# A change to a kernel

A Trainium2 kernel in raw Bass. Each change is traced through the code before it is run; then its result is given, and at the end why.

## The inputs

From the reference program:

~~~python
kernel_name = 'mk_audio_tower_d1_tok_audfeat512_r4_936d05'
~~~

The reference program's inputs, by name, type and shape:

~~~text
x: float32 [64, 32, 250]
L0_tok_W_ve: float32 [128, 32]
L0_tok_b_ve: float32 [128]
L0_tok_W_lin: float32 [128, 128]
L0_tok_b_lin: float32 [128]
L0_attn_w_qkv: float32 [384, 128]
L0_attn_w_out: float32 [128, 128]
L0_attn_b_out: float32 [128]
L0_ffn_attn_w: float32 [128, 1]
L0_ffn_attn_b: float32 [1]
L0_ffn_gate_w: float32 [128, 8]
L0_ffn_gate_b: float32 [8]
L0_ffn_w1: float32 [8, 128, 512]
L0_ffn_b1: float32 [8, 512]
L0_ffn_w2: float32 [8, 512, 128]
L0_ffn_b2: float32 [8, 128]
~~~

## The kernel

This version passes the check below. Parts that the changes do not touch are left out, as marked.

~~~python
import math
from contextlib import ExitStack
import numpy as np
import concourse.bass as bass
from concourse import mybir
F32 = mybir.dt.float32
BF16 = mybir.dt.bfloat16
U32 = mybir.dt.uint32
ALU = mybir.AluOpType
ACT = mybir.ActivationFunctionType
AX_X = mybir.AxisListType.X
B, C, T = 64, 32, 250
D = 128
NH, HD = 8, 16
E, HID, TOPK = 8, 512, 2
P = 125
NT = T // P
U = 4
G = B // U
HC = HID // D
VW = HD + 1
RING = 4
ALPHA = 0.1
LAMBDA = -math.log(0.9)
Q_SCALE = 1.0 / (math.sqrt(HD) * LAMBDA)
EPS = 1e-5
ROWS_DOT, ROWS_MAX = 3 * HD, 96
ROW_K, ROW_1, ROW_M = ROWS_MAX, ROWS_MAX + 1, ROWS_MAX + 2
ROWS_ALL = ROWS_MAX + 4
HG = 4
CG = D // HG
# ... lines 32 to 47 left out
    def __init__(self, first, u):
        self.first, self.u = first, u
    def plus(self, k):
        carry, u = divmod(self.u + k, U)
        return Row(self.first + U * carry if carry else self.first, u)
    @property
    def static(self):
        return isinstance(self.first, int)
    def count(self, each=1, upto=None):
        upto = each if upto is None else upto
        return self.first * each + (self.u * each + upto)
    @property
    def index(self):
        return self.first + self.u if self.u or self.static else self.first
    @property
    def exists(self):
        return not self.static or 0 <= self.first + self.u < B
    def after(self, k):
        return not self.static or self.first + self.u - k >= 0
def run_pipeline(eng, iteration):
    for i in range(-4, U):
        iteration(Row(0, 0).plus(i))
    with eng.Fori(U, B - 2 * U, U) as first:
        for u in range(U):
            iteration(Row(first, u))
    for i in range(B - 2 * U, B + 2):
        iteration(Row(0, 0).plus(i))
def dma_count(row, each):
    return 16 * each * (row.first // U + 1) if row.static else row.first * (16 * each // U) + 16 * each
def precedes_group(row, u):
    return row.exists and row.u == u and (not row.static or row.first + U < B)
def attention_phase(nc, h_all, xt_all, sg_all, consts, x, W_ve, W_lin_T, b_ve, b_lin, w_qkv_T,
                    w_out_T, b_out, attn_w, gate_w):
    with ExitStack() as ctx:
        def sb(name, shape, dt=F32):
            return ctx.enter_context(nc.sbuf_tensor(name, shape, dt))
        def sem(name):
            return ctx.enter_context(nc.semaphore(name))
        def bank(name):
            return ctx.enter_context(nc.psum_tensor(name, [D, 512], F32))
# ... lines 88 to 112 left out
        h_raw = sb("h_raw", [D, NT, D])
        h_in = sb("h_in", [D, NT, D])
        st1, st2 = sb("st1", [D, NT, 6]), sb("st2", [D, NT, 6])
        mv1, mv2 = sb("mv1", [D, NT, 2]), sb("mv2", [D, NT, 2])
        ve1, ve2 = sb("ve1", [D, 2, NT]), sb("ve2", [D, 2, NT])
        rs1, rs2 = sb("rs1", [D, 2, NT]), sb("rs2", [D, 2, NT])
        xn1, xn2 = sb("xn1", [D, NT, D]), sb("xn2", [D, NT, D])
        x1t = sb("x1t", [D, T])
        parts = sb("parts", [D, 4, T], BF16)
        v_sb = sb("v_sb", [D, RING, NT, NH, VW])
# ... lines 123 to 139 left out
        scratch = [nc.dram_tensor(f"scratch{i}", (4, D, T), BF16, kind="Internal").ap() for i in range(2)]
# ... lines 141 to 147 left out
        s_ends = sem("x_ends")
        (s_emb, s_hraw, s_hin, s_hres, s_st1, s_ag1, s_ve1, s_rp1, s_rs1, s_xn1, s_x1t, s_x1e, s_qk,
         s_qkh, s_qkl, s_v, s_vsb) = (sem(n) for n in (
            "embedded", "embedding_out", "bias_added", "residual_kept", "stats1", "aggr1", "var1",
# ... lines 152 to 156 left out
        (s_oev, s_oq, s_rec, s_on, s_ot, s_otb, s_prj, s_h2, s_st2, s_ag2, s_ve2, s_rp2, s_rs2, s_xn2,
         s_x2t, s_x2h, s_x2l, s_sg, s_sgo) = (sem(n) for n in (
            "o_out", "o_by_token", "recip", "o_normed", "o_turned", "o_turned_out", "o_projected",
            "h2_made", "stats2", "aggr2", "var2", "power2", "rstd2", "norm2", "norm2_turned",
            "norm2_hi", "norm2_lo", "router_product", "router_out"))
        def head(which, row, h, rows, lo, n):
            return stacks[0:rows, row.u, which, h, lo:lo + n]
        def x_group(group):
            return x.rearrange("(g q) c t -> g (q c) t", q=U)[group]
        def wide(a, n=NT):
            return a.rearrange("p (o d) -> p o d", o=1).broadcast_to([a.shape[0], n, a.shape[1]])
        block = ctx.enter_context(nc.Block())
        @block.sync
        def _(sp):
# ... lines 171 to 176 left out
            sp.dma_start(b_ve_col, b_ve.rearrange("(d o) -> d o", o=1)).then_inc(s_w, 16)
            sp.dma_start(b_lin_row, b_lin.partition_broadcast(D)).then_inc(s_w, 16)
            sp.dma_start(b_out_row[:], b_out.partition_broadcast(D)).then_inc(s_w, 16)
            sp.dma_start(w_q_raw, w_qkv_T[:, 0:D]).then_inc(s_w, 16)
            sp.dma_start(w_att[:, 1:3, :], w_qkv_T[:, D:3 * D].rearrange("p (a d) -> p a d", a=2)).then_inc(s_w, 16)
            sp.dma_start(w_att[:, 3, :], w_out_T).then_inc(s_w, 16)
            sp.dma_start(wrf[:, 0:1], attn_w).then_inc(s_w, 16)
            sp.dma_start(wrf[:, 1:1 + E], gate_w).then_inc(s_w, 16)
            sp.wait_ge(s_keep, 2 + 2 * RING)
            def max_rows(row):
                sp.wait_ge(s_mr, row.count())
                sp.dma_start(stacks[ROW_M:ROW_M + 2, row.u, 0, :, :].rearrange("r h (t p) -> r (h t) p", t=NT),
                             mxt[:]).then_inc(s_mrow[row.u], 16)
            def parts_out(row):
                sp.wait_ge(s_qkh, row.count())
                sp.wait_ge(s_qkl, row.count())
                sp.dma_start(scratch[row.u % 2].rearrange("g p t -> p g t"), parts[:]).then_inc(s_parts[row.u], 16)
            def stack(row):
                sp.wait_ge(s_parts[row.u], dma_count(row, 1))
                for which, to, first, n in ((0, 0, 0, 2), (1, 0, 2, 1), (0, 2, 1, 1), (1, 1, 2, 2)):
                    sp.dma_start(stacks[to * HD:(to + n) * HD, row.u, which, :, :],
                                 scratch[row.u % 2][first:first + n].rearrange("g (d h) t -> g d (h t)", d=HD)
                                 ).then_inc(s_stack[row.u], 16)
            def iteration(i):
                emb, new, nxt = i.plus(4), i.plus(3), i.plus(1)
                if new.exists:
                    parts_out(new)
                if nxt.exists:
                    max_rows(nxt)
                if new.exists:
                    stack(new)
                if precedes_group(emb, 0):
                    sp.wait_ge(s_diff, emb.first // U + 1)
                    sp.dma_start(x_raw[:], x_group(emb.first // U + 1)).then_inc(s_x, 16)
            run_pipeline(sp, iteration)
        @block.gpsimd
        def _(pool):
            pool.memset(power[:], -0.5).then_inc(s_pv, 1)
            pool.memset(v_sb[:], 1.0).then_inc(s_pv, 1)
            pool.wait_ge(s_pv, 2)
            pool.wait_ge(s_w, 16 * 10)
            pool.wait_ge(s_pw, 2)
            def embed_out(row):
                pool.wait_ge(s_hraw, row.count())
                if row.after(1):
                    pool.wait_ge(s_xn1, row.plus(-1).count(NT))
                    pool.wait_ge(s_hres, row.plus(-1).count())
                pool.tensor_tensor(h_in[0:P, :, :], h_raw[0:P, :, :], wide(bias_in[0:P, :]), ALU.add).then_inc(s_hin, 1)
            def keep_residual(row):
                pool.wait_ge(s_hin, row.count())
                pool.tensor_tensor(h_all[0:P, row.index, :].rearrange("p (t d) -> p t d", t=NT), h_in[0:P, :, :],
                                   wide(b_out_row[0:P, :]), ALU.add).then_inc(s_hres, 1)
            def deviation(row, ve, rs, s_var, s_pow, s_rs):
                pool.wait_ge(s_var, row.count(2))
                pool.tensor_tensor(rs[0:P, 0, :], ve[0:P, 0, :], power[0:P, :], ALU.pow).then_inc(s_pow, 1)
                pool.wait_ge(s_pow, row.count())
                pool.tensor_tensor(rs[0:P, 1, :], ve[0:P, 1, :], rs[0:P, 0, :], ALU.mult).then_inc(s_rs, 1)
            def iteration(i):
                emb, done = i.plus(4), i.plus(-2)
                if emb.exists:
                    embed_out(emb)
                if done.exists:
                    deviation(done, ve2, rs2, s_ve2, s_rp2, s_rs2)
                if emb.exists:
                    deviation(emb, ve1, rs1, s_ve1, s_rp1, s_rs1)
                    keep_residual(emb)
            run_pipeline(pool, iteration)
        @block.scalar
        def _(act):
            act.wait_ge(s_pv, 2)
            def embed_out(row):
                act.wait_ge(s_emb, row.count())
                if row.after(1):
                    act.wait_ge(s_hin, row.plus(-1).count())
                act.copy(h_raw[0:P, :, :].rearrange("p t d -> p (t d)"), ps_in[0:P, 0:NT * D]).then_inc(s_hraw, 1)
            def normed(row, src, rs, xn, s_rs, s_turned, s_done):
                act.wait_ge(s_rs, row.count())
                if row.after(1):
                    act.wait_ge(s_turned, row.plus(-1).count())
                for t in range(NT):
                    act.activation(xn[0:P, t, :], src(t), ACT.Identity, bias=rs[0:P, 1, t:t + 1],
                                   scale=rs[0:P, 0, t:t + 1]).then_inc(s_done, 1)
            def norm1_out(row):
                act.wait_ge(s_x1t, row.count())
                if row.after(1):
                    act.wait_ge(s_v, row.plus(-1).count())
                act.copy(x1t[:], ps_in[:, 0:T]).then_inc(s_x1e, 1)
            def qk_hi(row):
                act.wait_ge(s_qk, row.count())
                if row.after(1):
                    act.wait_ge(s_parts[(row.u - 1) % RING], dma_count(row.plus(-1), 1))
                act.copy(parts[:, 1:3, :], ps_qk[:, 0:2 * T].rearrange("p (a t) -> p a t", a=2)).then_inc(s_qkh, 1)
            def v_out(row):
                act.wait_ge(s_v, row.count())
                act.copy(v_sb[0:P, row.u, :, :, 0:HD],
                         ps_tail[0:P, 0:NT * D].rearrange("p (t h d) -> p t h d", t=NT, h=NH)).then_inc(s_vsb, 1)
            def exps(row, h):
                act.wait_ge(s_st, row.count(NH, h + 1))
                if h % HG == 0 and row.after(1):
                    act.wait_ge(s_pvp, row.plus(-1).count(2, h // HG + 1))
                act.activation(pt[0:P, h, :, :].rearrange("p a t -> p (a t)"),
                               ps_st[h % 2][0:P, 0:NT * T], ACT.Exp, scale=LAMBDA).then_inc(s_exp, 1)
            def max_out(row):
                act.wait_ge(s_mt, row.count())
                if row.after(1):
                    act.wait_ge(s_mrow[(row.u - 1) % RING], dma_count(row.plus(-1), 1))
                act.copy(mxt[:], ps_max[0:2 * NH * NT, :]).then_inc(s_mr, 1)
            def o_out(row, g):
                act.wait_ge(s_pvp, row.count(2, g + 1))
                if row.after(1):
                    act.wait_ge(s_oq, row.plus(-1).count())
                act.copy(o_sb[:, g, :], ps_o[:, 0:T]).then_inc(s_oev, 1)
            def o_turned_out(row):
                act.wait_ge(s_ot, row.count())
                if row.after(1):
                    act.wait_ge(s_prj, row.plus(-1).count())
                act.copy(ot[:], ps_tail[:, 0:T]).then_inc(s_otb, 1)
            def norm2_hi(row):
                act.wait_ge(s_x2t, row.count())
                act.copy(xt_all[:, row.index, 0, :], ps_qk[:, 0:T]).then_inc(s_x2h, 1)
            def iteration(i):
                emb, new, nxt, old, done = i.plus(4), i.plus(3), i.plus(1), i.plus(-1), i.plus(-2)
                for h in range(NH):
                    if i.exists:
                        exps(i, h)
                    if h == 1 and new.exists:
                        qk_hi(new)
                    if h == 1 and emb.exists:
                        embed_out(emb)
                    if h == 2 and old.exists:
                        o_out(old, 1)
                    if h == 2 and new.exists:
                        v_out(new)
                    if h == 3 and nxt.exists:
                        max_out(nxt)
                    if h == 3 and done.exists:
                        normed(done, lambda t: h_all[0:P, done.index, t * D:(t + 1) * D], rs2, xn2, s_rs2, s_x2t, s_xn2)
                    if h == 4 and emb.exists:
                        normed(emb, lambda t: h_in[0:P, t, :], rs1, xn1, s_rs1, s_x1t, s_xn1)
                    if h == 5 and done.exists:
                        norm2_hi(done)
                    if h == 5 and old.exists:
                        o_turned_out(old)
                    if h == 6 and i.exists:
                        o_out(i, 0)
                    if h == 6 and emb.exists:
                        norm1_out(emb)
            run_pipeline(act, iteration)
        @block.vector
        def _(dve):
            dve.memset(keep[:], 1.0 - ALPHA).then_inc(s_prep, 1)
            dve.memset(x_diff[:, 0:1], 0.0).then_inc(s_prep, 1)
            dve.memset(w_emb[:], 0.0).then_inc(s_prep, 1)
            dve.memset(ps_o[:, 0:T], 0.0).then_inc(s_prep, 1)
            dve.wait_ge(s_const, 32)
            dve.tensor_copy(identb[:], identf[:]).then_inc(s_keep, 1)
            dve.tensor_copy(diag[:].rearrange("p a t -> p (a t)"), const[:, D:D + NT * P]).then_inc(s_keep, 1)
            for which in range(2):
                at = D + NT * P + which * T
                for r in range(RING):
                    dve.tensor_copy(stacks[:, r, which, :, :], wide(const[:, at:at + T], NH)).then_inc(s_keep, 1)
            dve.wait_ge(s_w, 16 * 10)
            dve.tensor_scalar(w_att[:, 0, :], w_q_raw, Q_SCALE, None, ALU.mult).then_inc(s_wv, 1)
            dve.tensor_copy(wrh[:], wrf[:]).then_inc(s_wv, 1)
            dve.wait_ge(s_wv, 2)
            dve.tensor_tensor(wrl[:], wrf[:], wrh[:], ALU.subtract).then_inc(s_wv, 1)
            dve.tensor_scalar(b_ve_wide, identf[:], 0.0, b_ve_col, ALU.mult, ALU.add).then_inc(s_wv, 1)
            dve.wait_ge(s_pw, 1)
            dve.wait_ge(s_prep, 4)
            dve.tensor_tensor(bias_in[:], ps_in[:, D:2 * D], b_lin_row, ALU.add).then_inc(s_pw, 1)
            for q in range(U):
                r = slice(q * C, (q + 1) * C)
                dve.tensor_scalar(w_emb[r, q, :], ps_in[r, 0:D], ALPHA / 2, None, ALU.mult).then_inc(s_pw, 1)
            kept = keep[:].broadcast_to([D, T - 1])
            def differences(group):
                dve.wait_ge(s_x, group * 16 + 16)
                dve.tensor_tensor(x_diff[:, 1:T], x_raw[:, 1:T], x_raw[:, 0:T - 1], ALU.subtract).then_inc(s_diff, 1)
                dve.wait_ge(s_diff, group + 1)
                dve.tensor_scalar(starts[:], x_diff[:, 0:T:T - 1], 1.0 / ALPHA, None, ALU.mult).then_inc(s_ends, 1)
            def average_forward(group):
                dve.wait_ge(s_ends, group * 3 + 1)
                dve.tensor_tensor_scan(x_left[:, 1:T], kept, x_diff[:, 1:T], starts[:, 0:1],
                                       ALU.mult, ALU.add).then_inc(s_scan, 1)
                dve.tensor_copy(x_left[:, 0:1], starts[:, 0:1]).then_inc(s_ends, 1)
            def average_backward(group):
                dve.wait_ge(s_scan, group * 2 + 1)
                dve.tensor_tensor_scan(x_diff[:, T - 2::-1], kept, x_diff[:, T - 2::-1], starts[:, 1:2],
                                       ALU.mult, ALU.add).then_inc(s_scan, 1)
                dve.tensor_copy(x_diff[:, T - 1:T], starts[:, 1:2]).then_inc(s_ends, 1)
            def both_averages(group, last_row):
                dve.wait_ge(s_scan, group * 2 + 2)
                dve.wait_ge(s_ends, group * 3 + 3)
                if last_row is not None:
                    dve.wait_ge(s_emb, last_row.count())
                dve.tensor_tensor(x_sum[:], x_left[:], x_diff[:], ALU.add).then_inc(s_smooth, 1)
                dve.wait_ge(s_smooth, group * 2 + 1)
                dve.memset(x_diff[:, 0:1], 0.0).then_inc(s_smooth, 1)
            def score_max(row, h):
                dve.wait_ge(s_s, row.count(NH, h + 1))
                if h == 0 and row.after(1):
                    dve.wait_ge(s_ml, row.plus(-1).count())
                dve.tensor_reduce(mx[0:P, h * NT:(h + 1) * NT],
                                  ps_s[h % 2][0:P, 0:NT * T].rearrange("p (a t) -> p a t", a=NT),
                                  AX_X, ALU.max).then_inc(s_max, 1)
            def max_parts(row):
                dve.wait_ge(s_max, row.count(NH))
                if row.after(1):
                    dve.wait_ge(s_mt, row.plus(-1).count())
                dve.tensor_copy(mxp[0:P, 0, :], mx[0:P, :]).then_inc(s_mh, 1)
                dve.wait_ge(s_mh, row.count())
                dve.tensor_tensor(mxp[0:P, 1, :], mx[0:P, :], mxp[0:P, 0, :], ALU.subtract).then_inc(s_ml, 1)
            def stats(row, src, st, s_stat):
                for t in range(NT):
                    dve.bn_stats(st[0:P, t, :], src(t)).then_inc(s_stat, 1)
            def aggregate(row, st, mv, ve, s_agg, s_var):
                for t in range(NT):
                    dve.bn_aggr(mv[0:P, t, :], st[0:P, t, :]).then_inc(s_agg, 1)
                dve.wait_ge(s_agg, row.count(NT))
                dve.tensor_scalar(ve[0:P, 0, :], mv[0:P, :, 1], EPS, None, ALU.add).then_inc(s_var, 1)
                dve.tensor_scalar(ve[0:P, 1, :], mv[0:P, :, 0], -1.0, None, ALU.mult).then_inc(s_var, 1)
            def low(row, dst, psum, hi, s_hi, s_lo):
                dve.wait_ge(s_hi, row.count())
                dve.tensor_tensor(dst, psum, hi, ALU.subtract).then_inc(s_lo, 1)
            def o_normed(row):
                dve.wait_ge(s_oq, row.count())
                o = ps_tail[0:P, :].rearrange("p (t h d) -> p t h d", t=NT, h=NH)
                dve.reciprocal(o_rec[0:P, :, :], o[:, :, :, HD]).then_inc(s_rec, 1)
                dve.wait_ge(s_rec, row.count())
                rec = o_rec[0:P, :, :].rearrange("p t (h o) -> p t h o", o=1).broadcast_to([P, NT, NH, HD])
                dve.tensor_tensor(o_n[0:P, :, :, :], o[:, :, :, 0:HD], rec, ALU.mult).then_inc(s_on, 1)
            def residual(row):
                dve.wait_ge(s_prj, row.count())
                dve.wait_ge(s_hres, row.count())
                h = h_all[0:P, row.index, :]
                dve.tensor_tensor(h, ps_tail[0:P, 0:NT * D], h, ALU.add).then_inc(s_h2, 1)
            def router_out(row):
                dve.wait_ge(s_sg, row.count())
                dve.tensor_copy(sg_all[0:P, row.index, :, :].rearrange("p t e -> p (t e)"),
                                ps_o[0:P, 0:NT * (1 + E)]).then_inc(s_sgo, 1)
            differences(0)
            average_forward(0)
            average_backward(0)
            both_averages(0, None)
            def iteration(i):
                emb, new, mid, nxt, old, done = (i.plus(k) for k in (4, 3, 2, 1, -1, -2))
                for h in range(NH):
                    if h == 0 and done.exists:
                        dve.wait_ge(s_h2, done.count())
                    if h == 1 and done.exists:
                        dve.wait_ge(s_st2, done.count(NT))
                    if h == 3 and emb.exists:
                        dve.wait_ge(s_st1, emb.count(NT))
                    row, g = (nxt, NH - 1) if h == 0 else (mid, h - 1)
                    if row.exists:
                        score_max(row, g)
                    if h == 0 and nxt.exists:
                        max_parts(nxt)
                    if h == 0 and done.exists:
                        stats(done, lambda t: h_all[0:P, done.index, t * D:(t + 1) * D], st2, s_st2)
                    if h == 1 and done.exists:
                        aggregate(done, st2, mv2, ve2, s_ag2, s_ve2)
                    if h == 1 and new.exists:
                        low(new, parts[:, 0:4:3, :], ps_qk[:, 0:2 * T].rearrange("p (a t) -> p a t", a=2),
                            parts[:, 1:3, :], s_qkh, s_qkl)
                    if h == 2 and emb.exists:
                        dve.wait_ge(s_hin, emb.count())
                        stats(emb, lambda t: h_in[0:P, t, :], st1, s_st1)
                    if h == 3 and emb.exists:
                        aggregate(emb, st1, mv1, ve1, s_ag1, s_ve1)
                    if h == 4 and old.exists:
                        o_normed(old)
                    if h == 5 and done.exists:
                        low(done, xt_all[:, done.index, 1, :], ps_qk[:, 0:T], xt_all[:, done.index, 0, :],
                            s_x2h, s_x2l)
                    if h == 7 and old.exists:
                        residual(old)
                    if h == 7 and done.exists:
                        router_out(done)
                    if precedes_group(emb, U - 1):
                        group = emb.first // U + 1
                        if h == 2:
                            differences(group)
                        if h == 3:
                            average_forward(group)
                        if h == 5:
                            average_backward(group)
                        if h == 6:
                            both_averages(group, emb)
            run_pipeline(dve, iteration)
        @block.tensor
        def _(pe):
            pe.wait_ge(s_w, 16 * 10)
            pe.matmul(ps_in[:, 0:D], w_ve_wide, w_linT, start=True, stop=True)
            pe.wait_ge(s_wv, 4)
            pe.matmul(ps_in[:, D:2 * D], b_ve_wide, w_linT, start=True, stop=True).then_inc(s_pw, 1)
            pe.wait_ge(s_pw, 2 + U)
            pe.wait_ge(s_keep, 2 + 2 * RING)
            def embed(row):
                if row.u == 0:
                    pe.wait_ge(s_smooth, row.first // U * 2 + 1)
                if row.after(1):
                    pe.wait_ge(s_x1e, row.plus(-1).count())
                for t in range(NT):
                    last = pe.matmul(ps_in[0:P, t * D:(t + 1) * D], x_sum[:, t * P:(t + 1) * P],
                                     w_emb[:, row.u, :], start=True, stop=True)
                last.then_inc(s_emb, 1)
            def turn(dst, src):
                for t in range(NT):
                    last = pe.transpose(dst[:, t * P:(t + 1) * P], src(t), identf[0:P, 0:P])
                return last
            def turn_norm1(row):
                if row.after(3):
                    pe.wait_ge(s_mr, row.plus(-3).count())
                pe.wait_ge(s_xn1, row.count(NT))
                turn(ps_in, lambda t: xn1[0:P, t, :]).then_inc(s_x1t, 1)
            def qk(row):
                pe.wait_ge(s_x1e, row.count())
                if row.after(6):
                    pe.wait_ge(s_x2l, row.plus(-6).count())
                elif row.after(1):
                    pe.wait_ge(s_qkl, row.plus(-1).count())
                for a in range(2):
                    last = pe.matmul(ps_qk[:, a * T:(a + 1) * T], w_att[:, a, :], x1t[:], start=True, stop=True)
                last.then_inc(s_qk, 1)
            def values(row):
                if row.after(5):
                    pe.wait_ge(s_h2, row.plus(-5).count())
                elif row.after(1):
                    pe.wait_ge(s_vsb, row.plus(-1).count())
                for t in range(NT):
                    last = pe.matmul(ps_tail[0:P, t * D:(t + 1) * D], x1t[:, t * P:(t + 1) * P], w_att[:, 2, :],
                                     start=True, stop=True)
                last.then_inc(s_v, 1)
            def scores(row, h):
                if h == 0:
                    pe.wait_ge(s_stack[row.u], dma_count(row, 4))
                if h >= 2 or row.after(1):
                    pe.wait_ge(s_max, row.count(NH, h - 1))
                for t in range(NT):
                    last = pe.matmul(ps_s[h % 2][0:P, t * T:(t + 1) * T], head(0, row, h, ROWS_MAX, t * P, P),
                                     head(1, row, h, ROWS_MAX, 0, T), start=True, stop=True)
                last.then_inc(s_s, 1)
            def turn_max(row):
                pe.wait_ge(s_ml, row.count())
                if row.plus(3).exists:
                    pe.wait_ge(s_hraw, row.plus(3).count())
                else:
                    pe.wait_ge(s_mr, row.plus(-1).count())
                pe.transpose(ps_max[0:2 * NH * NT, :], mxp[0:P, :, :].rearrange("p a h -> p (a h)"),
                             identb[0:P, 0:P]).then_inc(s_mt, 1)
            def scores_t(row, h):
                if h == 0:
                    pe.wait_ge(s_mrow[row.u], dma_count(row, 1))
                if h >= 2 or row.after(1):
                    pe.wait_ge(s_exp, row.count(NH, h - 1))
                for t in range(NT):
                    dst = ps_st[h % 2][0:P, t * T:(t + 1) * T]
                    pe.matmul(dst, head(1, row, h, ROWS_ALL, t * P, P), head(0, row, h, ROWS_ALL, 0, T),
                              start=True, stop=True)
                    last = pe.matmul(dst[:, t * P:(t + 1) * P], identb[0:P, 0:P], diag[0:P, t, :],
                                     start=False, stop=True, skip_group_check=True)
                last.then_inc(s_st, 1)
            def weigh(row, g):
                pe.wait_ge(s_exp, row.count(NH, HG * (g + 1)))
                if g == 0:
                    pe.wait_ge(s_vsb, row.count())
                    if row.after(1):
                        pe.wait_ge(s_oev, row.plus(-1).count(2))
                elif row.after(2):
                    pe.wait_ge(s_sgo, row.plus(-2).count())
                else:
                    pe.wait_ge(s_oev, row.count(2, 1))
                for k in range(NT):
                    for j in range(HG):
                        last = pe.matmul(ps_o[CG * j:CG * j + VW, 0:T],
                                         v_sb[0:P, row.u, k, HG * g + j, :], pt[0:P, HG * g + j, k, :],
                                         start=(k == 0), stop=(k == NT - 1))
                last.then_inc(s_pvp, 1)
            def turn_to_tokens(row):
                if row.plus(4).exists:
                    pe.wait_ge(s_vsb, row.plus(4).count())
                else:
                    pe.wait_ge(s_h2, row.plus(-1).count())
                pe.wait_ge(s_oev, row.count(2))
                for t in range(NT):
                    for g in range(2):
                        last = pe.transpose(ps_tail[0:P, (2 * t + g) * D:(2 * t + g + 1) * D],
                                            o_sb[:, g, t * P:(t + 1) * P], identf[:])
                last.then_inc(s_oq, 1)
            def turn_o(row):
                pe.wait_ge(s_on, row.count())
                turn(ps_tail, lambda t: o_n[0:P, t, :, :].rearrange("p h d -> p (h d)")).then_inc(s_ot, 1)
            def project(row):
                pe.wait_ge(s_otb, row.count())
                for t in range(NT):
                    last = pe.matmul(ps_tail[0:P, t * D:(t + 1) * D], ot[:, t * P:(t + 1) * P], w_att[:, 3, :],
                                     start=True, stop=True)
                last.then_inc(s_prj, 1)
            def turn_norm2(row):
                if row.plus(5).exists:
                    pe.wait_ge(s_qkl, row.plus(5).count())
                pe.wait_ge(s_xn2, row.count(NT))
                turn(ps_qk, lambda t: xn2[0:P, t, :]).then_inc(s_x2t, 1)
            def router(row):
                if row.plus(2).exists:
                    pe.wait_ge(s_oev, row.plus(2).count(2, 1))
                else:
                    pe.wait_ge(s_sgo, row.plus(-1).count())
                pe.wait_ge(s_x2l, row.count())
                for t in range(NT):
                    dst = ps_o[0:P, t * (1 + E):(t + 1) * (1 + E)]
                    for n, (part, w) in enumerate(((0, wrh), (0, wrl), (1, wrh))):
                        last = pe.matmul(dst, xt_all[:, row.index, part, t * P:(t + 1) * P], w[:],
                                         start=(n == 0), stop=(n == 2))
                last.then_inc(s_sg, 1)
            def iteration(i):
                emb, new, mid, nxt, old, done = (i.plus(k) for k in (4, 3, 2, 1, -1, -2))
                for h in range(NH):
                    if i.exists:
                        scores_t(i, h)
                    row, g = (nxt, NH - 1) if h == 0 else (mid, h - 1)
                    if row.exists:
                        scores(row, g)
                    if h == 0 and new.exists:
                        qk(new)
                    if h == 0 and emb.exists:
                        embed(emb)
                    if h == 1 and old.exists:
                        weigh(old, 1)
                    if h == 2 and new.exists:
                        values(new)
                    if h == 2 and nxt.exists:
                        turn_max(nxt)
                    if h == 3 and old.exists:
                        turn_to_tokens(old)
                    if h == 4 and i.exists:
                        weigh(i, 0)
                    if h == 4 and done.exists:
                        turn_norm2(done)
                    if h == 5 and old.exists:
                        turn_o(old)
                    if h == 6 and emb.exists:
                        turn_norm1(emb)
                    if h == 7 and old.exists:
                        project(old)
                    if h == 7 and done.exists:
                        router(done)
            run_pipeline(pe, iteration)
def experts_phase(nc, h_all, xt_all, sg_all, consts, attn_b, gate_b, w1, b1, w2, b2, out):
    with ExitStack() as ctx:
        def sb(name, shape, dt=F32):
            return ctx.enter_context(nc.sbuf_tensor(name, shape, dt))
        def sem(name):
            return ctx.enter_context(nc.semaphore(name))
        def bank(name):
            return ctx.enter_context(nc.psum_tensor(name, [D, 512], F32))
        ps_h = [bank(f"ps_h{i}") for i in range(4)]
        ps_e = [bank(f"ps_e{i}") for i in range(2)]
        ps_y = bank("ps_y")
        ps_r = bank("ps_r")
        const = sb("const2", [D, D])
        identf = const[:]
        w1s = sb("w1s", [D, E, 2, HID], BF16)
        w2s = sb("w2s", [D, E, 2, HC, D], BF16)
        w1f = sb("w1f", [D, 2, HID])
        w2f = sb("w2f", [D, 2, HC, D])
        b1f = sb("b1f", [E, HID])
        b2f = sb("b2f", [E, D])
        attn_b_col = sb("attn_b_col", [B, 1])
        gate_b_row = sb("gate_b_row", [B, E])
        ones = sb("ones", [D, D])
        iota = sb("iota", [B, E])
        tok = sb("tok", [B, T])
        tok_e = sb("tok_e", [B, T])
        tok_w = sb("tok_w", [B, T])
        small = sb("small", [B, 16])
        tok_wt = sb("tok_wt", [D, NT, B])
        pooled = sb("pooled", [D, NT, B, E])
        logit = sb("logit", [B, E])
        gate_e = sb("gate_e", [B, E])
        gate = sb("gate", [B, E])
        top = sb("top", [B, 8])
        top_i = sb("top_i", [B, 8], U32)
        top_f = sb("top_f", [B, TOPK])
        weight = sb("weight", [B, TOPK])
        spread = sb("spread", [B, TOPK, B])
        onehot = sb("onehot", [B, TOPK, E])
        onehot_t = sb("onehot_t", [E, TOPK * B])
        chosen = sb("chosen", [1, B * TOPK], U32)
        weight_bc = sb("weight_bc", [D, TOPK, B])
        b1_sel = sb("b1_sel", [D, HC, TOPK, B])
        b2_sel = sb("b2_sel", [D, TOPK, B])
        hid = sb("hid", [D, TOPK, HC, T])
        hid_h = sb("hid_h", [D, TOPK, HC, T], BF16)
        hid_l = sb("hid_l", [D, TOPK, HC, T], BF16)
        eo = sb("eo", [D, TOPK, T])
        y0 = sb("y0", [D, T])
        y = sb("y", [D, T])
        out_sb = sb("out_sb", [D, NT * D])
        s_c, s_cast = sem("router_constants"), sem("experts_split")
        s_w = [sem(f"expert_weights{i}") for i in range(2)]
        s_wh, s_cast_ones, s_oh = sem("expert_hi"), sem("router_fills"), sem("choice_spread")
        s_r, s_rv, s_ra, s_idx = sem("router_pe"), sem("router_dve"), sem("router_act"), sem("chosen_ready")
        s_h, s_hid, s_hh, s_hl = sem("hidden"), sem("hidden_gelu"), sem("hidden_hi"), sem("hidden_lo")
        s_e, s_eo, s_y, s_yt, s_o, s_w_out = (sem(n) for n in (
            "expert_out", "expert_gelu", "weighted", "weighted_turned", "out_ready", "out_written"))
        block = ctx.enter_context(nc.Block())
        @block.sync
        def _(sp):
            sp.dma_start(const[:], consts[:, 0:D]).then_inc(s_c, 16)
            sp.dma_start(attn_b_col[:], attn_b.partition_broadcast(B)).then_inc(s_c, 16)
            sp.dma_start(gate_b_row[:], gate_b.partition_broadcast(B)).then_inc(s_c, 16)
            sp.dma_start(b1f[:], b1).then_inc(s_c, 16)
            sp.dma_start(b2f[:], b2).then_inc(s_c, 16)
            for e in range(E):
                if e >= 2:
                    sp.wait_ge(s_cast, 2 * (e - 1))
                sp.dma_start(w1f[:, e % 2, :], w1[e]).then_inc(s_w[e % 2], 16)
                sp.dma_start(w2f[:, e % 2, :, :], w2[e].rearrange("(c p) o -> p c o", p=D)).then_inc(s_w[e % 2], 16)
            sp.wait_ge(s_rv, 16)
            sp.dma_start(chosen[:], top_i[:, 0:TOPK]).then_inc(s_idx, 16)
            with sp.Fori(0, B, 1) as b:
                sp.wait_ge(s_o, b + 1)
                sp.dma_start(out[b].rearrange("(t p) d -> p t d", p=P),
                             out_sb[0:P, :].rearrange("p (t d) -> p t d", t=NT)).then_inc(s_w_out, 16)
            sp.wait_ge(s_w_out, 16 * B)
        @block.gpsimd
        def _(pool):
            pool.memset(ones[:], 1.0).then_inc(s_cast_ones, 1)
            for e in range(E):
                pool.memset(iota[:, e:e + 1], float(e))
            pool.memset(small[:, 8:9], 0.0).then_inc(s_cast_ones, 1)
        @block.scalar
        def _(act):
            act.wait_ge(s_rv, 2)
            act.activation(tok_e[:], tok[:], ACT.Exp, bias=small[:, 0:1], accum_out=small[:, 1:2]).then_inc(s_ra, 1)
            act.wait_ge(s_rv, 9)
            act.activation(gate_e[:], logit[:], ACT.Exp, bias=small[:, 3:4], accum_out=small[:, 4:5]).then_inc(s_ra, 1)
            def hidden(b, k, s):
                if not isinstance(b, int) or b > 0:
                    act.wait_ge(s_hl, s - 1)
                for half in range(2):
                    act.wait_ge(s_h, s * 2 + half + 1)
                    for j in range(2):
                        c = 2 * half + j
                        last = act.activation(hid[:, k, c, :], ps_h[2 * k + half][:, j * T:(j + 1) * T], ACT.Gelu,
                                              bias=b1_sel[:, c, k, at(b)])
                    last.then_inc(s_hid, 1)
            def output(b, k, s):
                act.wait_ge(s_e, s + 1)
                if not isinstance(b, int) or b > 0:
                    act.wait_ge(s_y, s - 1)
                act.activation(eo[:, k, :], ps_e[k][:, 0:T], ACT.Gelu, bias=b2_sel[:, k, at(b)]).then_inc(s_eo, 1)
            act.wait_ge(s_rv, 19)
            run_steps(act, hidden, output)
        @block.vector
        def _(dve):
            def split(e):
                dve.wait_ge(s_w[e % 2], 32 * (e // 2 + 1))
                dve.tensor_copy(w1s[:, e, 0, :], w1f[:, e % 2, :]).then_inc(s_wh, 1)
                dve.tensor_copy(w2s[:, e, 0, :, :], w2f[:, e % 2, :, :]).then_inc(s_wh, 1)
                dve.wait_ge(s_wh, 2 * (e + 1))
                dve.tensor_tensor(w1s[:, e, 1, :], w1f[:, e % 2, :], w1s[:, e, 0, :], ALU.subtract).then_inc(s_cast, 1)
                dve.tensor_tensor(w2s[:, e, 1, :, :], w2f[:, e % 2, :, :], w2s[:, e, 0, :, :],
                                  ALU.subtract).then_inc(s_cast, 1)
            dve.wait_ge(s_c, 16 * 5)
            dve.wait_ge(s_cast_ones, 2)
# ... lines 744 to 795 left out
            def hidden(b, k, s):
                dve.wait_ge(s_hid, s * 2 + 2)
                if not isinstance(b, int) or b > 0:
                    dve.wait_ge(s_e, s - 1)
                dve.tensor_copy(hid_h[:, k, :, :], hid[:, k, :, :]).then_inc(s_hh, 1)
                dve.wait_ge(s_hh, s + 1)
                dve.tensor_tensor(hid_l[:, k, :, :], hid[:, k, :, :], hid_h[:, k, :, :], ALU.subtract).then_inc(s_hl, 1)
            def output(b, k, s):
                dve.wait_ge(s_eo, s + 1)
                if k == 0:
                    if not isinstance(b, int) or b > 0:
                        dve.wait_ge(s_y, s)
                    dve.tensor_scalar(y0[:], eo[:, 0, :], weight_bc[:, 0, at(b)], None, ALU.mult).then_inc(s_y, 1)
                    return
                dve.wait_ge(s_y, s)
                if not isinstance(b, int) or b > 0:
                    dve.wait_ge(s_yt, b)
                dve.scalar_tensor_tensor(y[:], eo[:, 1, :], weight_bc[:, 1, at(b)], y0[:], ALU.mult,
                                         ALU.add).then_inc(s_y, 1)
            def finish(b):
                dve.wait_ge(s_yt, b + 1)
                if not isinstance(b, int) or b > 0:
                    dve.wait_ge(s_w_out, 16 * b)
                dve.tensor_tensor(out_sb[0:P, :], ps_y[0:P, 0:NT * D], h_all[0:P, b, :], ALU.add).then_inc(s_o, 1)
# ... lines 820 to 853 left out
            def load_choices(s, n):
                place = chosen[0:1, s:s + n] if isinstance(s, int) else chosen[0:1, bass.ds(s, n)]
                return nc.values_load_multi_w_load_instructions(
                    place, engines=[mybir.EngineType.PE], min_val=0, max_val=E - 1,
                    skip_runtime_bounds_check_because="they are max_index's places among E columns")[1]
            def hidden(b, k, s, e):
                if not isinstance(b, int) or b > 0:
                    pe.wait_ge(s_hid, s * 2 - 2)
                for half in range(2):
                    for j in range(2):
                        c = 2 * half + j
                        dst = ps_h[2 * k + half][:, j * T:(j + 1) * T]
                        for n, (wp, xp) in enumerate(((0, 0), (0, 1), (1, 0))):
                            last = pe.matmul(dst, w1s[:, e, wp, c * D:(c + 1) * D], xt_all[:, b, xp, :],
                                             start=(n == 0), stop=(n == 2))
                    last.then_inc(s_h, 1)
            def output(b, k, s, e):
                pe.wait_ge(s_hl, s + 1)
                if not isinstance(b, int) or b > 0:
                    pe.wait_ge(s_eo, s - 1)
                for c in range(HC):
                    for n, (wp, part) in enumerate(((0, hid_h), (0, hid_l), (1, hid_h))):
                        last = pe.matmul(ps_e[k][:, 0:T], w2s[:, e, wp, c, :], part[:, k, c, :],
                                         start=(c == 0 and n == 0), stop=(c == HC - 1 and n == 2))
                last.then_inc(s_e, 1)
            def finish(b):
                pe.wait_ge(s_y, b * 2 + 2)
                if not isinstance(b, int) or b > 0:
                    pe.wait_ge(s_o, b)
                for t in range(NT):
                    last = pe.transpose(ps_y[0:P, t * D:(t + 1) * D], y[:, t * P:(t + 1) * P], identf)
                last.then_inc(s_yt, 1)
            run_steps(pe, hidden, output, finish, load_choices)
def at(i):
    return slice(i, i + 1) if isinstance(i, int) else bass.ds(i, 1)
def run_steps(eng, hidden, output, finish=None, load_choices=None):
    def chosen(s, n):
        return [(e,) for e in load_choices(s, n)] if load_choices is not None else [()] * n
    def row(b, first=False, last=False):
        e = chosen(b * 2, TOPK if last else 2 * TOPK)
        for k in range(TOPK):
            if not last:
                hidden(b + 1, k, b * 2 + 2 + k, *e[TOPK + k])
            output(b, k, b * 2 + k, *e[k])
            if k == 0 and finish is not None and not first:
                finish(b - 1)
# ... lines 900 to 908 left out
def bass_audio_tower(nc, consts, x, W_ve, W_lin_T, b_ve, b_lin, w_qkv_T, w_out_T, b_out,
                     attn_w, attn_b, gate_w, gate_b, w1, b1, w2, b2, out):
    with ExitStack() as ctx:
        h_all = ctx.enter_context(nc.sbuf_tensor("h_all", [D, B, NT * D], F32))
        xt_all = ctx.enter_context(nc.sbuf_tensor("xt_all", [D, B, 2, T], BF16))
        sg_all = ctx.enter_context(nc.sbuf_tensor("sg_all", [D, B, NT, 1 + E], F32))
        attention_phase(nc, h_all, xt_all, sg_all, consts, x, W_ve, W_lin_T, b_ve, b_lin, w_qkv_T,
                        w_out_T, b_out, attn_w, gate_w)
        experts_phase(nc, h_all, xt_all, sg_all, consts, attn_b, gate_b, w1, b1, w2, b2, out)
_INS = ["x", "W_ve", "W_lin_T", "b_ve", "b_lin", "w_qkv_T", "w_out_T", "b_out", "attn_w", "attn_b",
        "gate_w", "gate_b", "w1", "b1", "w2", "b2"]
def kernel(x, L0_tok_W_ve, L0_tok_b_ve, L0_tok_W_lin, L0_tok_b_lin, L0_attn_w_qkv, L0_attn_w_out,
# ... lines 921 to 936 left out
    for name, a in laid_out.items():
        a = np.ascontiguousarray(a)
        arrays[f"in_{name}"] = a
        args.append(nc.dram_tensor(f"in_{name}", a.shape, mybir.dt.from_np(a.dtype), kind="ExternalInput").ap())
    args.append(nc.dram_tensor("out_h", (B, T, D), F32, kind="ExternalOutput").ap())
# ... lines 942 to 945 left out
~~~

## The check

Each version is built for the chip and then run in the instruction-level simulator with its race detector on. The run must end, and the outputs must be finite and agree with the reference within bounds. A version can fail by a data race, a semaphore race, a deadlock, NaN or inf, wrong values, a read of memory that it has not written, or a refusal by the build. The simulator fills memory that was never written with NaN and refuses most reads of bytes that still belong to an earlier tile. The race detector takes semaphore waits and drains, with what follows from them, as order. Queue order serves between TensorE's matmuls and transposes, except in the row-tile case below; on another engine it does not order a compute instruction's write after an earlier compute instruction's read, whatever the distance. It also counts as data races, when nothing orders them, two engines on one PSUM bank and 32-partition quadrant, reads included; two matmuls from different row tiles of one tiling mode into one bank and quadrant; and two Pool instructions in which different Q7 cores both read or both write the same 16 partitions, the cores being counted from each operand's start partition. A wait on an engine's compute instruction covers its earlier compute instructions. Most reads of SBUF or PSUM bytes last written under another tensor's name are refused, padding included.

## Change 1, to the kernel above

~~~diff
--- before.py
+++ after.py
@@ -301,24 +301,24 @@
                         exps(i, h)
                     if h == 1 and new.exists:
                         qk_hi(new)
-                    if h == 1 and emb.exists:
+                    if h == 2 and emb.exists:
                         embed_out(emb)
-                    if h == 2 and old.exists:
-                        o_out(old, 1)
                     if h == 2 and new.exists:
                         v_out(new)
-                    if h == 3 and nxt.exists:
-                        max_out(nxt)
+                    if h == 3 and old.exists:
+                        o_out(old, 1)
                     if h == 3 and done.exists:
                         normed(done, lambda t: h_all[0:P, done.index, t * D:(t + 1) * D], rs2, xn2, s_rs2, s_x2t, s_xn2)
-                    if h == 4 and emb.exists:
-                        normed(emb, lambda t: h_in[0:P, t, :], rs1, xn1, s_rs1, s_x1t, s_xn1)
+                    if h == 4 and nxt.exists:
+                        max_out(nxt)
                     if h == 5 and done.exists:
                         norm2_hi(done)
-                    if h == 5 and old.exists:
-                        o_turned_out(old)
+                    if h == 5 and emb.exists:
+                        normed(emb, lambda t: h_in[0:P, t, :], rs1, xn1, s_rs1, s_x1t, s_xn1)
                     if h == 6 and i.exists:
                         o_out(i, 0)
+                    if h == 6 and old.exists:
+                        o_turned_out(old)
                     if h == 6 and emb.exists:
                         norm1_out(emb)
             run_pipeline(act, iteration)
@@ -424,7 +424,7 @@
                         dve.wait_ge(s_h2, done.count())
                     if h == 1 and done.exists:
                         dve.wait_ge(s_st2, done.count(NT))
-                    if h == 3 and emb.exists:
+                    if h == 4 and emb.exists:
                         dve.wait_ge(s_st1, emb.count(NT))
                     row, g = (nxt, NH - 1) if h == 0 else (mid, h - 1)
                     if row.exists:
@@ -435,17 +435,17 @@
                         stats(done, lambda t: h_all[0:P, done.index, t * D:(t + 1) * D], st2, s_st2)
                     if h == 1 and done.exists:
                         aggregate(done, st2, mv2, ve2, s_ag2, s_ve2)
-                    if h == 1 and new.exists:
+                    if h == 2 and new.exists:
                         low(new, parts[:, 0:4:3, :], ps_qk[:, 0:2 * T].rearrange("p (a t) -> p a t", a=2),
                             parts[:, 1:3, :], s_qkh, s_qkl)
-                    if h == 2 and emb.exists:
+                    if h == 3 and emb.exists:
                         dve.wait_ge(s_hin, emb.count())
                         stats(emb, lambda t: h_in[0:P, t, :], st1, s_st1)
-                    if h == 3 and emb.exists:
+                    if h == 4 and emb.exists:
                         aggregate(emb, st1, mv1, ve1, s_ag1, s_ve1)
-                    if h == 4 and old.exists:
+                    if h == 5 and old.exists:
                         o_normed(old)
-                    if h == 5 and done.exists:
+                    if h == 6 and done.exists:
                         low(done, xt_all[:, done.index, 1, :], ps_qk[:, 0:T], xt_all[:, done.index, 0, :],
                             s_x2h, s_x2l)
                     if h == 7 and old.exists:
@@ -456,7 +456,7 @@
                         group = emb.first // U + 1
                         if h == 2:
                             differences(group)
-                        if h == 3:
+                        if h == 4:
                             average_forward(group)
                         if h == 5:
                             average_backward(group)
@@ -599,21 +599,21 @@
                         scores(row, g)
                     if h == 0 and new.exists:
                         qk(new)
-                    if h == 0 and emb.exists:
+                    if h == 1 and emb.exists:
                         embed(emb)
-                    if h == 1 and old.exists:
+                    if h == 1 and new.exists:
+                        values(new)
+                    if h == 2 and old.exists:
                         weigh(old, 1)
-                    if h == 2 and new.exists:
-                        values(new)
-                    if h == 2 and nxt.exists:
+                    if h == 3 and nxt.exists:
                         turn_max(nxt)
-                    if h == 3 and old.exists:
+                    if h == 4 and old.exists:
                         turn_to_tokens(old)
-                    if h == 4 and i.exists:
-                        weigh(i, 0)
                     if h == 4 and done.exists:
                         turn_norm2(done)
-                    if h == 5 and old.exists:
+                    if h == 5 and i.exists:
+                        weigh(i, 0)
+                    if h == 6 and old.exists:
                         turn_o(old)
                     if h == 6 and emb.exists:
                         turn_norm1(emb)
~~~

### Trace

1. The hunks in order.
- Act: `embed_out(emb)` goes h1 to h2 (ps_in, h_raw, s_hraw). `o_out(old, 1)` goes h2 to h3, now after `v_out(new)` (ps_o, o_sb, s_oev; v_sb, s_vsb). `max_out` goes h3 to h4 (mxt, s_mr), `normed(emb)` h4 to h5 (xn1), and `o_turned_out` h5 to h6 (ot, s_otb).
- DVE, first spot: the wait on s_st1 goes h3 to h4.
- DVE, next: `low(new)` goes h1 to h2 (parts, ps_qk), `stats(emb)` h2 to h3, `aggregate(emb)` h3 to h4, `o_normed` h4 to h5 (ps_tail), and `low(done)` h5 to h6 (ps_qk, xt_all).
- DVE, last: `average_forward` goes h3 to h4 (x_left, starts, s_scan).
- PE: `embed` goes h0 to h1. `values(new)` goes h2 to h1 and `weigh(old, 1)` h1 to h2, so the two swap. `turn_max` goes h2 to h3, `turn_to_tokens` h3 to h4, `weigh(i, 0)` h4 to h5, and `turn_o` h5 to h6.

2. New order on PE, after `scores_t(i,h)` and `scores`: h0 qk(new); h1 embed(emb), values(new); h2 weigh(old,1); h3 turn_max(nxt); h4 turn_to_tokens(old), turn_norm2(done); h5 weigh(i,0); h6 turn_o(old), turn_norm1(emb); h7 project(old), router(done).
Act, after `exps(i,h)`: h1 qk_hi; h2 embed_out, v_out; h3 o_out(old,1), normed(done); h4 max_out; h5 norm2_hi, normed(emb); h6 o_out(i,0), o_turned_out, norm1_out.

3. ps_in, hunks of `embed_out`, `max_out` and `turn_max`. The declaration of ps_max is left out; the waits suggest that it shares this bank. Is the chain kept? embed(emb) waits `s_x1e` of emb-1, embed_out waits `s_emb`, turn_max(nxt) waits `s_hraw` of nxt+3 = emb, max_out waits `s_mt`, turn_norm1(emb) waits `s_mr` of emb-3 = nxt, and norm1_out waits `s_x1t`. Each hand-over has its own wait, and slots h1, h2, h3, h4, h6, h6 run in that order. Nothing breaks here.

4. ps_qk, hunks of both `low` calls. qk(new) waits `s_x2l` of new-6 = i-3, which DVE's low made at h6 of the trip before. low(new) waits `s_qkh`, turn_norm2(done) at h4 waits `s_qkl` of done+5 = new, norm2_hi waits `s_x2t`, and low(done) waits `s_x2h`. The order is closed by semaphores.

5. ps_tail with `values` earlier. For i=2: new=5, so `pe.wait_ge(s_h2, row.plus(-5).count())` wants residual(0), made at DVE h7 of i=1. For i=1: new=4 waits `s_vsb` of row 3, and turn_to_tokens(0) follows at h4 with `s_vsb` of row 4. Then o_normed waits `s_oq`, turn_o waits `s_on`, o_turned_out waits `s_ot`, project waits `s_otb`, and residual waits `s_prj`. The bank is handed over properly.

6. x1t. values(new) reads it after qk(new), which waited `s_x1e`; norm1_out(emb) waits `s_v` of emb-1 = new before overwriting it. Sound.

7. v_sb, the swap of `values(new)` and `weigh(old, 1)`. The slot is `row.u`, with RING = U = 4. new = i+3 and old = i-1 differ by 4, so both use the same slot: for i=1, new=4 and old=0 are both slot 0; for i=30, 33 and 29 are both slot 1; for i=60, 63 and 59 are both slot 3. The writer is v_out(new): `act.copy(v_sb[0:P, row.u, :, :, 0:HD], ...)`, whose only wait is `act.wait_ge(s_v, row.count())`. The reader is weigh(old,1): `v_sb[0:P, row.u, k, HG * g + j, :]`, heads 4 to 7, which the copy covers.
Does anything make the copy wait for that reader?

8. Before the change there were at least two links. On PE, weigh(old,1) at h1 stood before values(new) at h2, so `s_v` covered it. On Act, o_out(old,1) with `act.wait_ge(s_pvp, row.count(2, g + 1))` stood just before v_out in h2. The change reverses both.
Now s_v(new) is raised at PE h1, before weigh(old,1) is issued at h2, and Act meets `s_pvp` for old's second half only in o_out at h3, after the copy.

9. Can an earlier Act wait give the order indirectly? Before v_out(4) in i=1, Act has passed exps(1,0), whose `s_pvp` wait is row 0 `count(2, 1)` = 1, so only weigh(0,0). It has also passed exps(1,2), needing s_st from scores_t(1,2), which PE issues before weigh(0,1). embed_out(5) waits `s_emb` from PE h1 and `s_hin` of row 4. The wait for `s_pvp` = 2 sits in exps(1,4), two slots later. So no path leads from weigh(0,1) to the copy.
The opposite order is missing too: weigh(0,1) waits s_exp of row 0, which is 8, and for row 0 `s_oev` = 1; its `s_vsb` wait belongs to g == 0 only. Reader and writer are unordered both ways. As the Trainium skill's overview states, engines run in parallel and are synchronised only by semaphores.
The first meeting is i=1, and it recurs on every trip while new exists. If the copy lands first, row 0's heads 4 to 7 are weighted with row 4's values.

10. Does a deadlock come before that? Act h2 needs s_emb and s_v from PE h1. PE h3 turn_max needs s_hraw (Act h2) and s_ml (DVE h0). DVE h3 needs s_hin from Pool, after Act h2. PE h4 turn_to_tokens needs o_out(old,1) at Act h3, which needs weigh at PE h2. turn_norm2 at PE h4 needs normed(done) at Act h3, fed by Pool from DVE h1. Act h5 normed(emb) needs DVE h4. PE h6 turn_o needs DVE h5, and turn_norm1 needs Act h5 and h4. DVE h6 needs Act h5; PE h7 needs Act h6 and DVE h6. scores(mid,5) at PE h6 needs score_max(mid,3), issued in DVE h4 before aggregate. Every need points to an earlier slot, or to an earlier place in the same slot; no cycle.

11. ps_o and pt. weigh(old,1) waits `s_sgo` of old-2 = i-3, from DVE h7 of the trip before. o_out(old,1) raises s_oev before weigh(i,0) waits for it, o_out(i,0) feeds router(done), and exps(i,4) waits `s_pvp` of old, count 2. All still hold, and no semaphore's increments change order.

12. Averages. average_forward at h4 waits `s_ends` = 3g+1 from differences at h2; backward at h5 waits `s_scan` = 2g+1; both_averages at h6 waits s_scan, s_ends and `s_emb`, and embed is at PE h1. x_left's former reader was already waited for through s_smooth. Good.

13. Weighing: run_steps and the experts phase are untouched, and no operand or shape is new. The one fault is v_sb: Act's copy of row new against PE's read by weigh(old,1), with no semaphore path either way. It is present on every schedule as a missing order, first met at i=1, and the detector should report it before any output could be compared. Wrong values are the lesser alternative. The forecast is a data race in SBUF.

Verdict before the run: it fails with a data race (chance of passing: 3 in 100).

### Result

The version failed with a data race.

~~~text
RaceCondition: Single-core race (core 0)
WRITE(v_sb) without proper synchronization with prior op READ(v_sb) which is PE instruction #151, but this WRITE is only synchronized with PE instructions through #148.
Prior Instruction I-3010 :  PE Matmult wait:S[o_out]>=1 out=[dt.float32@ps_o_set:[[512, 17], [1, 250]]] in=[dt.float32@pt_set+2000:[[4000, 125], [1, 250]], dt.float32@v_sb_set+68:[[1088, 125], [1, 17]]] start_tensor_calc=True stop_tensor_calc=False tile_size=(128, 32) tile_position=(0, 0) 
Current Instruction I-675 : ACT TensorCopy wait:S[v_product]>=5 out=[dt.float32@v_sb_set:[[1088, 125], [17, 16], [1, 16]]] in=[dt.float32@ps_tail_set:[[512, 125], [1, 256]]]  update:S[v_out]++1
~~~

## Trying a fix

Step 7 found this pair and step 9 its missing path: `v_out(4)`, the ACT write waiting only for `v_product` 5, against the `v_sb` read of `weigh(0, 1)`, PE instruction 151, covered only through 148. The copy needs `s_pvp` for row new-4, second half, which keeps both new placements on PE.

~~~diff
--- before.py
+++ after.py
@@ -269,4 +269,6 @@
             def v_out(row):
                 act.wait_ge(s_v, row.count())
+                if row.after(RING):
+                    act.wait_ge(s_pvp, row.plus(-RING).count(2))
                 act.copy(v_sb[0:P, row.u, :, :, 0:HD],
                          ps_tail[0:P, 0:NT * D].rearrange("p (t h d) -> p t h d", t=NT, h=NH)).then_inc(s_vsb, 1)
~~~

For row 4 the wait asks for `s_pvp` 2, raised by `weigh(0, 1)`; in general it is 2(new-4)+2, and all increments come from PE in order. That weigh needs `s_exp` and `s_sgo` from the trip before, while `embed_out` already precedes the copy on Act, so no cycle forms. Rows 0 to 3 skip the wait. A second hidden fault among the moved bank users is the remaining risk, but their waits were recounted and hold. Chance of passing: 91 in 100.

The patched version passed the check.

The run confirms that the added `s_pvp` wait removes the race and that nothing hid behind it in the simulator; the patched version was not run on a chip. It cures the fault and keeps every move of change 1, giving up the copy's overlap with the read; the work queued behind the copy on Act, such as `exps(i, 3)`, now follows that read too. Moving `v_out(new)` behind `o_out(old, 1)` could also serve. The forecast's "needs `s_exp` and `s_sgo`" is false for `weigh(0, 1)`: it waits `s_exp` and `s_oev` 1.

## Why change 1 failed

The rule comes from the check's statement and the overview of the Trainium skill: engines run in parallel, and only semaphores order one against another. In the original kernel the order of PE's queue under `s_v`, and the `s_pvp` wait of `o_out(old, 1)` ahead of the copy, each protected the slot. A chip is exposed too: if the copy lands first, row 0's heads 4 to 7 use row 4's values. The corruption itself was not run.

The trace in hindsight. Steps 7 to 9 decided it, and the run bore them out.

One loose claim in step 9: "The wait for `s_pvp` = 2 sits in exps(1,4), two slots later". The first such wait is in `o_out(0, 1)` at h3, one slot later, as step 8 had said; `exps(1, 4)` repeats the value.

Step 10's "fed by Pool from DVE h1" is incomplete: Pool also passes `embed_out(emb)`, needing Act h2, which adds no cycle.

Step 3's shared ps_max bank rested on left-out lines.

To carry over. When a ring slot is refilled on one engine and last read on another, and a change moves the refill, that reader or the instruction whose semaphore the refill waits for, check that the refill's own wait, or an earlier wait on its queue, still covers that last read.
